# Modulated norm, causal low-rank attention, and a top-2 routed expert feed-forward

A Trainium2 kernel in raw Bass, and a series of changes to it. Each change is traced through the code, then its result is given.

The kernel runs in stages, each with its own queues drawn from DMA, tensor, scalar, vector and GpSimd, tied together by counting semaphores. In `attend` it walks 32 pairs of heads with 16 units each: `score` fills `p_s[h]`, `maximum` writes `scor` and `nmax`, `exponent` writes one of four `prob` slots, `normalise` scales it, `turn` transposes it into `p_t`, `take` copies that to `probT`, and `values` accumulates into `p_y`, which `result` copies to `yT`. These steps run several units apart on different queues, with 24 transpose rounds per pair. The stage `after` projects the attention output, adds the residual and routes each token group, while the expert weights load into `w_all` for `experts`; `combine` then gathers the expert rows. Reuse of a slot or PSUM bank is held by semaphore counts that name an earlier unit, pair, tile or group.

## The inputs

The reference program's inputs, by name, type and shape:

~~~text
L0_attn_x: float32 [4, 1024, 256]
L0_attn_w_kv_down: float32 [256, 128]
L0_attn_w_kv_up: float32 [128, 2048]
L0_attn_w_q: float32 [256, 1024]
L0_attn_w_out: float32 [1024, 256]
L0_ffn_Wg: float32 [256, 8]
L0_ffn_gamma: float32 [8, 256]
L0_ffn_beta: float32 [8, 256]
L0_ffn_W1: float32 [8, 256, 1024]
L0_ffn_b1: float32 [8, 1024]
L0_ffn_W2: float32 [8, 1024, 256]
L0_ffn_b2: float32 [8, 256]
L0_c: float32 [4, 256]
L0_wmod: float32 [256, 1536]
~~~

## The kernel

This version passes the check below. Parts that the changes do not touch are left out, as marked.

~~~python
from contextlib import ExitStack
import concourse.bass as bass
from concourse import mybir
ALU = mybir.AluOpType
ACT = mybir.ActivationFunctionType
AX_X = mybir.AxisListType.X
F32 = mybir.dt.float32
F32R = mybir.dt.float32r
BF16 = mybir.dt.bfloat16
I32 = mybir.dt.int32
U32 = mybir.dt.uint32
ds = bass.ds
P = 128
B, T, C = 4, 1024, 256
H, D = 16, 64
HD = H * D
R = 128
E, TOP, F = 8, 2, 1024
N = B * T
TILES = N // P
G = 4
GROUPS = TILES // G
GB = T // (G * P)
KC = C // P
FC = F // P
QT = T // P
PAIRS = H // 2
NP = B * PAIRS
SCALE = float(D) ** -0.5
EPS_LN = 1e-5
EPS_FFN = 1e-6
MASKED = -1e30
REGION = N + P
ET = (N * TOP) // P + E
ETP = ET
CH = 2 * E * KC + E * FC + B * KC
DMA = 16
def need(eng, sem, value):
    if isinstance(value, int) and value <= 0:
        return
    eng.wait_ge(sem, value)
def held(eng, sem, value, spot):
    need(eng, sem, value)
    if not isinstance(value, int):
        eng.memset(spot, 0.0)
def rounds(eng, body, count):
    body(0)
    with eng.Fori(1, count) as i:
        body(i)
# ... lines 50 to 62 left out
def chunks(i):
    width = P * (i + 1)
    out = []
    at = 0
    while at < width:
        w = min(512, max(256, width - at))
        out.append((at, w))
        at += w
    return out
def block_kernel(nc, x, wkd, wku, wq, wo, wg, gamma, beta, w1, b1, w2, b2, c, wmod, out):
    top = ExitStack()
    with top:
        def sb(name, shape, dt=F32, ctx=top):
            return ctx.enter_context(nc.sbuf_tensor(name, shape, dt))
        def ps(name, cols, ctx):
            return ctx.enter_context(nc.psum_tensor(name, [P, cols], F32))
        def sem(name):
            return top.enter_context(nc.semaphore(name))
        xf = x.rearrange("b t c -> (b t) c")
        outf = out.rearrange("b t c -> (b t) c")
        def dram(name, shape):
            return nc.dram_tensor(name, shape, F32, kind="Internal").ap()
# ... lines 85 to 136 left out
def setup(nc, sb, ps, sem, v):
    with ExitStack() as mem:
# ... lines 139 to 164 left out
        with nc.Block() as block:
# ... lines 166 to 206 left out
            def _(act):
                act.wait_ge(s_channels, 1)
                act.activation(eT[:, :], cT, ACT.Exp, scale=-1.0).then_inc(s_exp, 1)
# ... lines 210 to 229 left out
            def _(dve):
# ... lines 231 to 234 left out
                dve.wait_ge(s_link, link.inc(dve.tensor_scalar(dT[:, :], eT[:, :], 1.0, None, ALU.add)))
                dve.wait_ge(s_link, link.inc(dve.reciprocal(qT[:, :], dT[:, :])))
                dve.tensor_tensor(silu[:, :, :].rearrange("p b k -> p (b k)"), cT, qT[:, :], ALU.mult).then_inc(s_silu, 1)
                dve.wait_ge(s_const, 13)
# ... lines 239 to 258 left out
def before(nc, sb, ps, sem, xf, wkd, wku, v_d, hT, latT, ident, mhalf, mod_cols):
    with ExitStack() as mem:
# ... lines 261 to 289 left out
        with nc.Block() as block:
            @block.sync
            def _(sp):
                sp.dma_start(w_kd[:, :, :], wkd.rearrange("(k p) n -> p k n", p=P)).then_inc(w_in, DMA)
                sp.dma_start(w_v[:, :], wku[:, HD:2 * HD]).then_inc(w_in, DMA)
                def load(g):
                    need(sp, xhat_done, G * g)
                    sp.dma_start(xt[:, :, :], xf[ds(g * (G * P), G * P), :].rearrange("(j p) c -> p j c", p=P)).then_inc(x_in, DMA)
                def store(g):
                    for j in range(G):
                        k = j % 2
                        sp.wait_ge(v_lo, G * g + j + 1)
                        sp.wait_ge(v_hi, G * g + j + 1)
                        sp.dma_start(v_d[ds((g * G + j) * P, P), :], vt[:, k, :]).then_inc(v_out[k], DMA)
# ... lines 304 to 311 left out
            def _(pool):
                def body(g):
                    pool.wait_ge(var_ready, g + 1)
                    pool.tensor_tensor(rstd[:, :], ve[:, :], mhalf[:, :], ALU.pow).then_inc(rstd_ready, 1)
                rounds(pool, body, GROUPS)
            @block.vector
            def _(dve):
# ... lines 319 to 334 left out
                def body(g):
                    last = isinstance(g, int) and g == GROUPS - 1
                    dve.wait_ge(lat_done, g + 1)
                    need(dve, v_done, G * g)
                    need(dve, latT_done, g)
                    dve.tensor_copy(lat[:, :], p_l[:, :]).then_inc(lat_copied, 1)
                    if not last:
                        norm_stats(g + 1)
                    for j in range(G):
                        k = j % 2
                        dve.wait_ge(v_done, G * g + j + 1)
                        need(dve, v_out[k], DMA * (2 * g + j // 2))
                        dve.tensor_copy(vt[:, k, 0:512], p_v[k][:, 0:512]).then_inc(v_lo, 1)
                        if j == 1 and not last:
                            norm(g + 1)
                norm_stats(0)
                norm(0)
                rounds(dve, body, GROUPS - 1)
                body(GROUPS - 1)
            @block.tensor
            def _(pe):
                pe.wait_ge(w_in, 2 * DMA)
                def body(g):
                    need(pe, h_done, KC * g)
                    for j in range(G):
                        pe.wait_ge(xhat_done, G * g + j + 1)
                        for k in range(KC):
                            mm = pe.transpose(p_x[:, k * 512 + j * P:k * 512 + (j + 1) * P],
                                              xh[:, j, k * P:(k + 1) * P], ident[:, :])
                    mm.then_inc(xT_done, 1)
                    pe.wait_ge(h_done, KC * g + KC)
                    for k in range(KC):
                        mm = pe.matmul(p_l[:, :], w_kd[:, k, :], hT[:, k, ds(g * (G * P), G * P)],
                                       start=(k == 0), stop=(k == KC - 1))
                    mm.then_inc(lat_done, 1)
                    pe.wait_ge(lat_copied, g + 1)
                    for j in range(G):
                        k = j % 2
                        need(pe, v_lo, G * g + j - 1)
                        need(pe, v_hi, G * g + j - 1)
                        for h in range(2):
                            mm = pe.matmul(p_v[k][:, h * 512:(h + 1) * 512], lat[:, j * P:(j + 1) * P],
                                           w_v[:, h * 512:(h + 1) * 512], start=True, stop=True)
                        mm.then_inc(v_done, 1)
                rounds(pe, body, GROUPS)
            @block.scalar
            def _(act):
                def body(g):
                    act.wait_ge(xT_done, g + 1)
                    b = g // GB
                    for k in range(KC):
                        act.activation(hT[:, k, ds(g * (G * P), G * P)], p_x[:, k * 512:(k + 1) * 512], ACT.Identity,
                                       scale=mod_cols[:, 1, k, ds(b, 1)], bias=mod_cols[:, 0, k, ds(b, 1)]).then_inc(h_done, 1)
                    act.wait_ge(lat_copied, g + 1)
                    act.copy(latT[:, ds(g * (G * P), G * P)], lat[:, :]).then_inc(latT_done, 1)
                    for j in range(G):
                        k = j % 2
                        act.wait_ge(v_done, G * g + j + 1)
                        need(act, v_out[k], DMA * (2 * g + j // 2))
                        act.copy(vt[:, k, 512:HD], p_v[k][:, 512:HD]).then_inc(v_hi, 1)
                rounds(act, body, GROUPS)
UNITS = 2 * QT
BLOCKS = [u // 2 + 1 for u in range(UNITS)]
ROUNDS = [(n + 3) // 4 for n in BLOCKS]
FIRST_ROUND = [sum(ROUNDS[:u]) for u in range(UNITS + 1)]
NR = FIRST_ROUND[UNITS]
assert GROUPS == E
LAG = 3
PROJECT_AT = (3, 6, 9, 12)
def attend(nc, sb, ps, sem, wq, wku, v_d, y_d, hT, latT, ident, causal):
    with ExitStack() as mem:
        q_s = [sb(f"a_q{k}", [P, 2, T], F32R, ctx=mem) for k in range(2)]
        k_a = [sb(f"a_ka{k}", [P, 2, T], F32R, ctx=mem) for k in range(2)]
        k_b = [sb(f"a_kb{k}", [P, 2, T], F32R, ctx=mem) for k in range(2)]
        high = sb("a_high", [P, 2, T], F32R, ctx=mem)
        low = sb("a_low", [P, 2, T], F32R, ctx=mem)
        w_q = sb("a_wq", [P, 2, KC, P], ctx=mem)
        w_k = sb("a_wk", [R, 2, P], ctx=mem)
        vals = sb("a_v", [P, 2, QT, P], ctx=mem)
        prob = sb("a_p", [P, 4, T], ctx=mem)
        scor = sb("a_s", [P, 2, T], ctx=mem)
        probT = sb("a_pT", [P, 2, 2, QT, P], ctx=mem)
        yT = sb("a_yT", [P, 2, T], ctx=mem)
        nmax = sb("a_nmax", [P, 2, UNITS], ctx=mem)
        rsum = sb("a_rsum", [P, 2, UNITS], ctx=mem)
        rinv = sb("a_rinv", [P, 2, UNITS], ctx=mem)
        spot = sb("a_spot", [P, 1], ctx=mem)
        p_s = [ps(f"a_ps{k}", T, mem) for k in range(2)]
        p_t = [ps(f"a_pt{k}", 512, mem) for k in range(2)]
        p_y = ps("a_py", 512, mem)
        p_p = ps("a_pp", 512, mem)
        w_ready = [sem(f"a_w_ready{k}") for k in range(2)]
        v_ready = [sem(f"a_v_ready{k}") for k in range(2)]
        qk_ready = [sem(f"a_qk_ready{k}") for k in range(2)]
        y_out = [sem(f"a_y_out{k}") for k in range(2)]
        projected = sem("a_projected")
        high_done = sem("a_high_done")
        low_done = sem("a_low_done")
        s_done = sem("a_s_done")
        max_done = sem("a_max_done")
        exp_done = sem("a_exp_done")
        inv_done = sem("a_inv_done")
        norm_done = sem("a_norm_done")
        t_done = sem("a_t_done")
        pT_ready = sem("a_pT_ready")
        pv_done = sem("a_pv_done")
        y_copied = sem("a_y_copied")
        QK = 12 * DMA
        def both(eng, body):
            body(0, 0)
            body(1, 1)
            with eng.Fori(1, NP // 2 - 1) as m:
                body(2 * m, 0)
                body(2 * m + 1, 1)
            body(NP - 2, 0)
            body(NP - 1, 1)
        def half(n, k):
            return n // 2 if isinstance(n, int) else (n - k) // 2
        def column(n):
            return (n // PAIRS) * T
        with nc.Block() as block:
            @block.sync
            def _(sp):
# ... lines 458 to 462 left out
                def load_values(n, k):
                    p = n % PAIRS
                    need(sp, pv_done, QT * (n - 1))
                    sp.dma_start(vals[:, k, :, :], v_d[ds(column(n), T), ds(p * P, P)].rearrange("(j p) n -> p j n", p=P)).then_inc(v_ready[k], DMA)
                def lay_out(n, k):
# ... lines 468 to 484 left out
                def store(n, k):
                    sp.wait_ge(y_copied, QT * (n + 1))
                    sp.dma_start(y_d[ds(n, 1), :, :].rearrange("a p t -> (a p) t"), yT[:, k, :]).then_inc(y_out[k], DMA)
                def body(n, k):
                    last = isinstance(n, int) and n == NP - 1
                    if not last:
                        load_values(n + 1, 1 - k)
                    if not (isinstance(n, int) and n >= NP - 2):
                        load_weights(n + 2, k)
                    if not (isinstance(n, int) and n == 0):
                        store(n - 1, 1 - k)
                    if not last:
                        lay_out(n + 1, 1 - k)
                load_weights(0, 0)
# ... lines 499 to 501 left out
                both(sp, body)
                store(NP - 1, 1)
                for k in range(2):
                    sp.wait_ge(y_out[k], DMA * NP // 2)
            @block.tensor
            def _(pe):
                def project(n, k, r):
                    if r == 0:
                        pe.wait_ge(w_ready[k], 2 * DMA * (half(n, k) + 1))
                    need(pe, low_done, 4 * n + r)
                    at = column(n) + 512 * (r % 2)
                    if r < 2:
                        for kc in range(KC):
                            mm = pe.matmul(p_p[:, :], w_q[:, k, kc, :], hT[:, kc, ds(at, 512)],
                                           start=(kc == 0), stop=(kc == KC - 1))
                    else:
                        mm = pe.matmul(p_p[:, :], w_k[:, k, :], latT[:, ds(at, 512)], start=True, stop=True)
                    mm.then_inc(projected, 1)
                def score(n, k, u):
                    i, h = u // 2, u % 2
                    if u == 0:
                        pe.wait_ge(qk_ready[k], QK * (half(n, k) + 1))
                    for at, w in chunks(i):
                        for part, keys in enumerate((k_a[k], k_b[k])):
                            mm = pe.matmul(p_s[h][:, at:at + w], q_s[k][:, h, i * P:(i + 1) * P],
                                           keys[:, h, at:at + w], start=(part == 0), stop=(part == 1))
                    mm.then_inc(s_done, 1)
                def turn(n, u):
                    for r in range(ROUNDS[u]):
                        at = FIRST_ROUND[u] + r
                        if r or u % 2:
                            need(pe, pT_ready, NR * n + at - 1)
                        for j in range(4 * r, min(4 * r + 4, BLOCKS[u])):
                            mm = pe.transpose(p_t[at % 2][:, (j % 4) * P:(j % 4 + 1) * P],
                                              prob[:, u % 4, j * P:(j + 1) * P], ident[:, :])
                        mm.then_inc(t_done, 1)
                def values(n, k, i):
                    if i == 0:
                        pe.wait_ge(v_ready[k], DMA * (half(n, k) + 1))
                    pe.wait_ge(pT_ready, NR * n + FIRST_ROUND[2 * i + 2])
                    need(pe, y_copied, QT * n + i)
                    for j in range(i + 1):
                        for h in range(2):
                            mm = pe.matmul(p_y[h * D:(h + 1) * D, 0:P], vals[:, k, j, h * D:(h + 1) * D],
                                           probT[:, i % 2, h, j, :], start=(j == 0), stop=(j == i),
                                           skip_group_check=True)
                    mm.then_inc(pv_done, 1)
                def body(n, k):
                    first = isinstance(n, int) and n == 0
                    last = isinstance(n, int) and n == NP - 1
                    for u in range(UNITS):
                        if first and u < LAG:
                            need(pe, max_done, u - 1)
                        else:
                            pe.wait_ge(norm_done, UNITS * n + u - LAG + 1)
                        score(n, k, u)
                        if u % 2 == 1:
                            if u >= 5:
                                values(n, k, (u - 5) // 2)
                            elif not first:
                                values(n - 1, 1 - k, QT + (u - 5) // 2)
                        if u >= LAG:
                            turn(n, u - LAG)
                        elif not first:
                            turn(n - 1, UNITS + u - LAG)
                        if u in PROJECT_AT and not last:
                            project(n + 1, 1 - k, PROJECT_AT.index(u))
                for r in range(4):
                    project(0, 0, r)
                both(pe, body)
                pe.wait_ge(norm_done, UNITS * NP)
                turn(NP - 1, UNITS - 3)
                values(NP - 1, 1, QT - 2)
                turn(NP - 1, UNITS - 2)
                turn(NP - 1, UNITS - 1)
                values(NP - 1, 1, QT - 1)
            @block.scalar
            def _(act):
                def part_high(n, r):
                    act.wait_ge(projected, 4 * n + r + 1)
                    if r == 0:
                        need(act, qk_ready[1], QK * (n // 2)) if isinstance(n, int) and n % 2 == 0 else None
                    act.copy(high[:, r // 2, (r % 2) * 512:(r % 2 + 1) * 512], p_p[:, :]).then_inc(high_done, 1)
                def exponent(n, k, u):
                    w = BLOCKS[u] * P
                    act.wait_ge(max_done, UNITS * n + u + 1)
                    need(act, t_done, NR * n + FIRST_ROUND[u - 3] if u >= 4 else NR * (n - 1) + FIRST_ROUND[UNITS + u - 3])
                    act.activation(prob[:, u % 4, 0:w], scor[:, u % 2, 0:w], ACT.Exp, scale=-1.0,
                                   bias=nmax[:, k, u:u + 1], accum_out=rsum[:, k, u:u + 1]).then_inc(exp_done, 1)
                def take(n, u):
                    i, h = u // 2, u % 2
                    for r in range(ROUNDS[u]):
                        at = FIRST_ROUND[u] + r
                        act.wait_ge(t_done, NR * n + at + 1)
                        if r == 0:
                            need(act, pv_done, QT * n + i - 1)
                        blocks = min(4, BLOCKS[u] - 4 * r)
                        act.copy(probT[:, i % 2, h, 4 * r:4 * r + blocks, :].rearrange("p j c -> p (j c)"),
                                 p_t[at % 2][:, 0:blocks * P]).then_inc(pT_ready, 1)
                def body(n, k):
                    first = isinstance(n, int) and n == 0
                    last = isinstance(n, int) and n == NP - 1
                    for u in range(UNITS):
                        if u >= LAG:
                            take(n, u - LAG)
                        elif not first:
                            take(n - 1, UNITS + u - LAG)
                        exponent(n, k, u)
                        if u in PROJECT_AT and not last:
                            if u == PROJECT_AT[0]:
                                act.wait_ge(qk_ready[k], QK * (half(n, k) + 1))
                            part_high(n + 1, PROJECT_AT.index(u))
                for r in range(4):
                    part_high(0, r)
                both(act, body)
                take(NP - 1, UNITS - 3)
                take(NP - 1, UNITS - 2)
                take(NP - 1, UNITS - 1)
            @block.vector
            def _(dve):
                def part_low(n, r):
                    dve.wait_ge(high_done, 4 * n + r + 1)
                    col = slice((r % 2) * 512, (r % 2 + 1) * 512)
                    dve.tensor_tensor(low[:, r // 2, col], p_p[:, :], high[:, r // 2, col].bitcast(F32),
                                      ALU.subtract).then_inc(low_done, 1)
                def maximum(n, k, u):
                    i, h = u // 2, u % 2
                    w = BLOCKS[u] * P
                    held(dve, s_done, UNITS * n + u + 1, spot[:, :])
                    dve.tensor_tensor_reduce(out=scor[:, h, 0:w], in0=p_s[h][:, 0:w],
                                             in1=causal[:, T - w:T], scale=-SCALE, scalar=3e38,
                                             op0=ALU.add, op1=ALU.min,
                                             accum_out=nmax[:, k, u:u + 1]).then_inc(max_done, 1)
                def normalise(n, k, u):
                    w = BLOCKS[u] * P
                    dve.wait_ge(exp_done, UNITS * n + u + 1)
                    dve.reciprocal(rinv[:, k, u:u + 1], rsum[:, k, u:u + 1]).then_inc(inv_done, 1)
                    dve.wait_ge(inv_done, UNITS * n + u + 1)
                    dve.tensor_scalar(prob[:, u % 4, 0:w], prob[:, u % 4, 0:w], rinv[:, k, u:u + 1], None,
                                      ALU.mult).then_inc(norm_done, 1)
                def result(n, k, i):
                    dve.wait_ge(pv_done, QT * n + i + 1)
                    if i == 0:
                        need(dve, y_out[k], DMA * half(n, k))
                    dve.tensor_copy(yT[:, k, i * P:(i + 1) * P], p_y[:, 0:P]).then_inc(y_copied, 1)
                def body(n, k):
                    first = isinstance(n, int) and n == 0
                    last = isinstance(n, int) and n == NP - 1
                    for u in range(UNITS):
                        maximum(n, k, u)
                        if u >= 1:
                            normalise(n, k, u - 1)
                        elif not first:
                            normalise(n - 1, 1 - k, UNITS - 1)
                        if u % 2 == 0:
                            if u >= 6:
                                result(n, k, u // 2 - 3)
                            elif not first:
                                result(n - 1, 1 - k, QT + u // 2 - 3)
                        if u in PROJECT_AT and not last:
                            if u == PROJECT_AT[0]:
                                dve.wait_ge(qk_ready[k], QK * (half(n, k) + 1))
                            part_low(n + 1, PROJECT_AT.index(u))
                for r in range(4):
                    part_low(0, r)
                both(dve, body)
                normalise(NP - 1, 1, UNITS - 1)
                result(NP - 1, 1, QT - 3)
                result(NP - 1, 1, QT - 2)
                result(NP - 1, 1, QT - 1)
def after(nc, sb, ps, sem, xf, y_d, wo, wg, w1, w2, w_all, w_in, x1_d, h2_d, rows_d, ident, mhalf,
          before_me, ones_bf, iota_e, base_e, mod_bc, counts, best, chosen, place):
    with ExitStack() as mem:
        spot = sb("c_spot", [P, 1], ctx=mem)
        spot_p = sb("c_spot_p", [P, 1], ctx=mem)
        w_o = sb("c_wo", [P, PAIRS, C], ctx=mem)
        w_g = sb("c_wg", [P, KC, E], ctx=mem)
        y_t = sb("c_y", [P, 2, PAIRS, 2 * P], ctx=mem)
        xt = sb("c_x", [P, G, C], ctx=mem)
        x1 = sb("c_x1", [P, G, C], ctx=mem)
# ... lines 682 to 699 left out
        posu = sb("c_posu", [P, G * TOP], U32, ctx=mem)
        p_o = ps("c_po", G * C, mem)
        p_x = ps("c_px", KC * 512, mem)
        p_r = ps("c_pr", 512, mem)
        p_k = ps("c_pk", 512, mem)
        c_w = sem("c_w")
        y_in = [sem(f"c_y_in{i}") for i in range(2)]
        x_in = sem("c_x_in")
        o_done = sem("c_o_done")
        chain = sem("c_chain")
        var_ready = sem("c_var_ready")
        rstd_ready = sem("c_rstd_ready")
        x1_done = sem("c_x1_done")
        h2_done = sem("c_h2_done")
        x1_out = sem("c_x1_out")
# ... lines 715 to 723 left out
        LINKS = 42
        with nc.Block() as block:
            @block.sync
            def _(sp):
                sp.dma_start(w_o[:, :, :], wo.rearrange("(a p) n -> p a n", p=P)).then_inc(c_w, DMA)
                sp.dma_start(w_g[:, :, :], wg.rearrange("(k p) n -> p k n", p=P)).then_inc(c_w, DMA)
                def load(g):
                    b, half = g // GB, g % GB
                    for i in range(2):
                        need(sp, o_done, 2 * g - 1 + i)
                        sp.dma_start(y_t[:, i, :, :], y_d[ds(b * PAIRS, PAIRS), :, ds(half * (G * P) + i * 2 * P, 2 * P)]
                                     .rearrange("a p t -> p a t")).then_inc(y_in[i], DMA)
                    need(sp, x1_done, g)
                    sp.dma_start(xt[:, :, :], xf[ds(g * (G * P), G * P), :].rearrange("(j p) c -> p j c", p=P)).then_inc(x_in, DMA)
                def store(g):
                    sp.wait_ge(x1_done, g + 1)
                    sp.dma_start(x1_d[ds(g * (G * P), G * P), :].rearrange("(j p) c -> p j c", p=P), x1[:, :, :]).then_inc(x1_out, DMA)
                    sp.wait_ge(h2_done, g + 1)
                    sp.dma_start(h2_d[ds(g * (G * P), G * P), :].rearrange("(j p) c -> p j c", p=P), h2[:, :, :]).then_inc(h2_out, DMA)
                def load_expert(e):
                    sp.dma_start(w_all[:, ds(e, 1), 0:KC * F].rearrange("p a (k f) -> p (a k) f", k=KC),
                                 w1[ds(e, 1)].rearrange("a (k p) f -> p (a k) f", p=P)).then_inc(w_in, DMA)
                    sp.dma_start(w_all[:, ds(e, 1), KC * F:].rearrange("p a (k c) -> p (a k) c", k=FC),
                                 w2[ds(e, 1)].rearrange("a (k p) c -> p (a k) c", p=P)).then_inc(w_in, DMA)
                load(0)
                with sp.Fori(0, GROUPS - 1) as g:
                    load(g + 1)
                    load_expert(g)
                    store(g)
                load_expert(GROUPS - 1)
                store(GROUPS - 1)
                sp.wait_ge(x1_out, DMA * GROUPS)
                sp.wait_ge(h2_out, DMA * GROUPS)
            @block.gpsimd
            def _(pool):
                def body(g):
                    for n in range(2):
                        pool.wait_ge(var_ready, 2 * g + n + 1)
                        pool.tensor_tensor(rstd[:, n, :], ve[:, n, :], mhalf[:, :], ALU.pow).then_inc(rstd_ready, 1)
                    pool.wait_ge(pos_done, g + 1)
                    pool.wait_ge(xh_done, g + 1)
                    pool.tensor_tensor(spot_p[:, :], mhalf[:, 0:1], mhalf[:, 0:1], ALU.add)
                    for j in range(G):
                        for t in range(TOP):
                            a = j * TOP + t
                            pool.indirect_dma_start(rows_d[:, :], bass.IndirectOffsetOnAxis(ap=posu[:, a:a + 1], axis=0),
                                                    xh[:, j, :], None).then_inc(sent, DMA)
                rounds(pool, body, GROUPS)
                pool.wait_ge(sent, DMA * TOP * TILES)
            @block.tensor
            def _(pe):
                pe.wait_ge(c_w, 2 * DMA)
                def project(g, i):
                    pe.wait_ge(y_in[i], DMA * (g + 1))
                    need(pe, x1_done, g)
                    for j in range(2):
                        for a in range(PAIRS):
                            mm = pe.matmul(p_o[:, (2 * i + j) * C:(2 * i + j + 1) * C], y_t[:, i, a, j * P:(j + 1) * P],
                                           w_o[:, a, :], start=(a == 0), stop=(a == PAIRS - 1))
                    mm.then_inc(o_done, 1)
                def body(g):
                    last = isinstance(g, int) and g == GROUPS - 1
                    if not last:
                        project(g + 1, 0)
                    pe.wait_ge(h2_done, g + 1)
                    need(pe, hT_copied, g * KC)
                    for j in range(G):
                        for k in range(KC):
                            mm = pe.transpose(p_x[:, k * 512 + j * P:k * 512 + (j + 1) * P],
                                              h2[:, j, k * P:(k + 1) * P], ident[:, :])
                    mm.then_inc(hT_done, 1)
                    if not last:
                        project(g + 1, 1)
                    pe.wait_ge(hT_copied, g * KC + KC)
                    for j in range(G):
                        for k in range(KC):
                            mm = pe.matmul(p_r[:, j * E:(j + 1) * E], h2T[:, k, j * P:(j + 1) * P], w_g[:, k, :],
                                           start=(k == 0), stop=(k == KC - 1))
                    mm.then_inc(r_done, 1)
                    pe.wait_ge(mark_done, g + 1)
                    for j in range(G):
                        pe.matmul(p_k[:, j * E:(j + 1) * E], before_me[:, :], mark[:, j, :], start=True, stop=False)
                        for i in range(j):
                            pe.matmul(p_k[:, j * E:(j + 1) * E], ones_bf[:, :], mark[:, i, :], start=False, stop=False)
                        mm = pe.matmul(p_k[:, j * E:(j + 1) * E], ones_bf[:, :], counts[:, :], start=False, stop=True)
                    mm.then_inc(rank_done, 1)
                project(0, 0)
                project(0, 1)
                rounds(pe, body, GROUPS - 1)
                body(GROUPS - 1)
            @block.scalar
            def _(act):
                def body(g):
                    act.wait_ge(hT_done, g + 1)
                    need(act, r_done, g)
                    for k in range(KC):
                        act.copy(h2T[:, k, :], p_x[:, k * 512:(k + 1) * 512]).then_inc(hT_copied, 1)
                rounds(act, body, GROUPS)
            @block.vector
            def _(dve):
                def body(g):
# ... lines 825 to 828 left out
                    def all_tiles(make, before_plain=True):
                        for j in range(G):
                            at = links.inc(make(j))
                        if before_plain:
                            dve.wait_ge(chain, at)
                        else:
                            held(dve, chain, at, spot[:, :])
                    def rows_of(w):
                        return over(mod_bc[:, ds(b, 1), w, :].rearrange("p a c -> p (a c)"), 1, G)
                    def two(w):
                        return over(mod_bc[:, ds(b, 1), w, :].rearrange("p a c -> p (a c)"), 1, 2)
                    def norm_stats(n, src, eps):
# ... lines 841 to 843 left out
                        dve.wait_ge(rstd_ready, 2 * g + n + 1)
                    dve.wait_ge(o_done, 2 * g + 2)
                    dve.wait_ge(x_in, DMA * (g + 1))
                    need(dve, x1_out, DMA * g)
                    for i in range(2):
                        link(dve.tensor_tensor(xn[:, 2 * i:2 * i + 2, :], p_o[:, i * 512:(i + 1) * 512].rearrange("p (j c) -> p j c", c=C),
                                               two(0), ALU.mult))
                    dve.tensor_tensor(x1[:, :, :], xn[:, :, :], xt[:, :, :], ALU.add).then_inc(x1_done, 1)
                    dve.wait_ge(x1_done, g + 1)
                    norm_stats(0, x1, EPS_LN)
                    all_tiles(lambda j: dve.tensor_scalar(xn[:, j, :], x1[:, j, :], mv[:, 0, j, 0:1], rstd[:, 0, j:j + 1],
# ... lines 855 to 865 left out
                    dve.wait_ge(r_done, g + 1)
                    held(dve, chain, links.inc(dve.tensor_copy(sc[:, :, :], p_r[:, 0:G * E].rearrange("p (j e) -> p j e", e=E))),
                         spot[:, :])
                    all_tiles(lambda j: dve.max(m8[:, j, :], sc[:, j, :]), False)
                    all_tiles(lambda j: dve.max_index(i8[:, j, :], m8[:, j, :], sc[:, j, :]))
# ... lines 871 to 885 left out
                    dve.tensor_copy(posu[:, :], pos[:, :, :].rearrange("p j t -> p (j t)")).then_inc(pos_done, 1)
                    assert links.k == LINKS, links.k
                rounds(dve, body, GROUPS)
def plan(nc, sb, ps, sem, rows_d, ones_bf, counts, zeros, base_e, part, iota_t, steps, tri8,
         best, chosen, place, gate, plan_e, plan_r, gather_at):
    with ExitStack() as mem:
# ... lines 892 to 920 left out
        with nc.Block() as block:
            @block.tensor
            def _(pe):
                pe.matmul(p_n[:, 0:E], ones_bf[:, :], counts[:, :], start=True, stop=True).then_inc(n_done, 1)
            @block.scalar
            def _(act):
                act.wait_ge(gap_done, 1)
                act.activation(eg[:, :], gap[:, :], ACT.Exp).then_inc(eg_done, 1)
# ... lines 929 to 936 left out
            def _(dve):
# ... lines 938 to 973 left out
                link(dve.tensor_tensor(gate[:, :, 2], gate[:, :, 0], gate[:, :, 1], ALU.add))
def experts(nc, sb, ps, sem, w_all, w_in, rows_d, eo_d, b2, ident, bias1, norm_g, norm_b,
            plan_e, plan_r):
    with ExitStack() as mem:
# ... lines 978 to 998 left out
        y_out = [sem(f"e_y_out{k}") for k in range(2)]
        def tiles(eng, body):
            body(0, 0)
            body(1, 1)
# ... lines 1003 to 1005 left out
        def half(j, k):
            return j // 2 if isinstance(j, int) else (j - k) // 2
        with nc.Block() as block:
# ... lines 1009 to 1012 left out
                def body(j, k):
                    need(sp, xT_done, j - 1)
                    row = sp.value_load(plan_r[0:1, ds(j, 1)], min_val=0, max_val=E * REGION - P)
                    sp.dma_start(xg[:, k, :], rows_d[ds(row, P), :]).then_inc(x_in[k], DMA)
                tiles(sp, body)
            @block.gpsimd
            def _(pool):
                def body(j, k):
                    pool.wait_ge(y_done, j + 1)
                    pool.dma_start(eo_d[ds(j * P, P), :], yo[:, k, :]).then_inc(y_out[k], DMA)
                tiles(pool, body)
                for k in range(2):
                    pool.wait_ge(y_out[k], DMA * ET // 2)
            @block.tensor
            def _(pe):
                pe.wait_ge(w_in, 2 * E * DMA)
                def turn_x(j, k):
                    pe.wait_ge(x_in[k], DMA * (half(j, k) + 1))
# ... lines 1031 to 1033 left out
                    mm.then_inc(xT_done, 1)
                def first(j):
                    e = pe.value_load(plan_e[0:1, ds(j, 1)], min_val=0, max_val=E - 1)
                    pe.wait_ge(xT_ready, KC * (j + 1))
# ... lines 1038 to 1053 left out
                def second(j):
# ... lines 1055 to 1058 left out
                    for f in range(FC):
                        mm = pe.matmul(p_o[:, 0:C], hT[:, f, :],
                                       w_all[:, ds(e, 1), KC * F + f * C:KC * F + (f + 1) * C].rearrange("p a n -> p (a n)"),
                                       start=(f == 0), stop=(f == FC - 1))
                    mm.then_inc(o_done, 1)
                turn_x(0, 0)
                first(0)
                turn_x(1, 1)
                turn_h(0)
                def body(j, k):
                    first(j)
                    if not (isinstance(j, int) and j == ET - 1):
                        turn_x(j + 1, 1 - k)
                    second(j - 1)
                    turn_h(j)
# ... lines 1074 to 1082 left out
                def body(j, k):
                    for q in range(2):
                        act.wait_ge(h_done, 2 * j + q + 1)
                        need(act, hT_done, 2 * (j - 1) + q + 1)
                        act.copy(hr[:, q * 512:(q + 1) * 512], p_h[:, q * 512:(q + 1) * 512]).then_inc(h_copied, 1)
                    e = act.value_load(plan_e[0:1, ds(j, 1)], min_val=0, max_val=E - 1)
                    act.wait_ge(hT_done, 2 * j + 1)
                    need(act, o_done, j)
                    for f in range(4):
                        act.activation(hT[:, f, :], p_t[0][:, f * P:(f + 1) * P], ACT.Relu,
                                       bias=bias1[:, ds(e, 1), f], scale=1.0).then_inc(hT_lo, 1)
                tiles(act, body)
            @block.vector
            def _(dve):
# ... lines 1097 to 1104 left out
                def finish(j, k):
                    e = dve.value_load(plan_e[0:1, ds(j, 1)], min_val=0, max_val=E - 1)
                    dve.wait_ge(o_done, j + 1)
                    need(dve, y_out[k], DMA * half(j, k))
                    dve.tensor_tensor(yo[:, k, :], p_o[:, 0:C], b2_bc[:, ds(e, 1), :].rearrange("p a c -> p (a c)"),
# ... lines 1110 to 1120 left out
                def body(j, k):
                    if not (isinstance(j, int) and j == ET - 1):
                        start_x(j + 1, 1 - k)
                    finish(j - 1, 1 - k)
                    hidden(j)
# ... lines 1126 to 1132 left out
def combine(nc, sb, sem, eo_d, x1_d, h2_d, outf, mod_bc, gate, gather_at):
    with ExitStack() as mem:
# ... lines 1135 to 1148 left out
        LINKS = 3 * G + 1
# ... lines 1150 to 1155 left out
        def half(g, k):
            return g // 2 if isinstance(g, int) else (g - k) // 2
        with nc.Block() as block:
            @block.gpsimd
            def _(pool):
                def body(g, k):
                    pool.wait_ge(at_ready, g + 1)
                    need(pool, res_done, g - 1)
                    need(pool, carried, g)
                    pool.tensor_tensor(spot_p[:, :], gate[:, 0, 0:1], gate[:, 0, 0:1], ALU.add).then_inc(carried, 1)
                    for j in range(G):
                        for t in range(TOP):
                            a = j * TOP + t
                            pool.indirect_dma_start(rows[:, k, j, t, :], None, eo_d[:, :],
                                                    bass.IndirectOffsetOnAxis(ap=at_now[:, k, a:a + 1], axis=0)).then_inc(rows_in[k], DMA)
                groups(pool, body)
# ... lines 1172 to 1175 left out
                def body(g, k):
                    need(sp, res_done, g - 1)
                    sp.dma_start(x1[:, k, :, :], x1_d[tokens(g), :].rearrange("(j p) c -> p j c", p=P)).then_inc(x_in[k], DMA)
                    sp.dma_start(h2[:, k, :, :], h2_d[tokens(g), :].rearrange("(j p) c -> p j c", p=P)).then_inc(x_in[k], DMA)
                groups(sp, body)
            @block.scalar
            def _(act):
                def body(g, k):
                    act.wait_ge(res_done, g + 1)
                    act.dma_start(outf[ds(g * (G * P), G * P), :].rearrange("(j p) c -> p j c", p=P), res[:, k, :, :]).then_inc(stored[k], DMA)
                groups(act, body)
                for k in range(2):
                    act.wait_ge(stored[k], DMA * GROUPS // 2)
            @block.vector
            def _(dve):
# ... lines 1191 to 1193 left out
                def body(g, k):
                    b = g // GB
                    if not (isinstance(g, int) and g >= GROUPS - 1):
                        where(g + 1, 1 - k)
                    dve.wait_ge(rows_in[k], DMA * G * TOP * (half(g, k) + 1))
                    dve.wait_ge(x_in[k], 2 * DMA * (half(g, k) + 1))
                    need(dve, stored[k], DMA * half(g, k))
                    need(dve, res_done, g)
                    links = Tally(chain, g, LINKS)
                    for j in range(G):
                        at = links.inc(dve.tensor_scalar(acc[:, j, :], rows[:, k, j, 0, :], gate[:, ds(g * G + j, 1), 0], None, ALU.mult))
                    dve.wait_ge(chain, at)
                    for j in range(G):
                        at = links.inc(dve.scalar_tensor_tensor(out=acc[:, j, :], in0=rows[:, k, j, 1, :],
                                                                scalar=gate[:, ds(g * G + j, 1), 1], in1=acc[:, j, :],
                                                                op0=ALU.mult, op1=ALU.add))
                    dve.wait_ge(chain, at)
                    for j in range(G):
                        at = links.inc(dve.scalar_tensor_tensor(out=acc[:, j, :], in0=h2[:, k, j, :],
                                                                scalar=gate[:, ds(g * G + j, 1), 2], in1=acc[:, j, :],
                                                                op0=ALU.mult, op1=ALU.add))
                    dve.wait_ge(chain, at)
                    gb = over(mod_bc[:, ds(b, 1), 3, :].rearrange("p a c -> p (a c)"), 1, G)
                    dve.wait_ge(chain, links.inc(dve.tensor_tensor(acc[:, :, :], acc[:, :, :], gb, ALU.mult)))
                    dve.tensor_tensor(res[:, k, :, :], acc[:, :, :], x1[:, k, :, :], ALU.add).then_inc(res_done, 1)
# ... lines 1219 to 1226 left out
_INS = ['L0_attn_x', 'L0_attn_w_kv_down', 'L0_attn_w_kv_up', 'L0_attn_w_q', 'L0_attn_w_out', 'L0_ffn_Wg',
        'L0_ffn_gamma', 'L0_ffn_beta', 'L0_ffn_W1', 'L0_ffn_b1', 'L0_ffn_W2', 'L0_ffn_b2', 'L0_c', 'L0_wmod']
_OUTS = [((B, T, C), 'float32')]
def kernel(**inputs):
# ... lines 1231 to 1236 left out
    for name in _INS:
        a = _np.ascontiguousarray(inputs[name])
        arrays[f"in_{name}_dram"] = a
        args.append(nc.dram_tensor(f"in_{name}_dram", a.shape, _mybir.dt.from_np(a.dtype), kind="ExternalInput").ap())
    for i, (shape, dtype) in enumerate(_OUTS):
        dt = _mybir.dt.from_np(_np.dtype(dtype))
        args.append(nc.dram_tensor(f"out_{i}_dram", shape, dt, kind="ExternalOutput").ap())
# ... lines 1244 to 1248 left out
~~~

## The check

Each version is built for the chip and then run in the instruction-level simulator with its race detector on. The run must end, and the outputs must be finite and agree with the reference within bounds. A version can fail by a data race (a PSUM bank conflict among them), a semaphore race, a deadlock, NaN or inf, wrong values, a read of memory that it has not written, or a refusal by the build. The simulator fills memory that was never written with NaN and refuses most reads of bytes that still belong to an earlier tile.

## Change 1, to the kernel above

~~~diff
--- before.py
+++ after.py
@@ -398,7 +398,6 @@
 ROUNDS = [(n + 3) // 4 for n in BLOCKS]
 FIRST_ROUND = [sum(ROUNDS[:u]) for u in range(UNITS + 1)]
 NR = FIRST_ROUND[UNITS]
-assert GROUPS == E
 LAG = 3
 PROJECT_AT = (3, 6, 9, 12)
 def attend(nc, sb, ps, sem, wq, wku, v_d, y_d, hT, latT, ident, causal):
@@ -521,16 +520,17 @@
                     i, h = u // 2, u % 2
                     if u == 0:
                         pe.wait_ge(qk_ready[k], QK * (half(n, k) + 1))
+                    need(pe, max_done, UNITS * n + u - 1)
                     for at, w in chunks(i):
                         for part, keys in enumerate((k_a[k], k_b[k])):
                             mm = pe.matmul(p_s[h][:, at:at + w], q_s[k][:, h, i * P:(i + 1) * P],
                                            keys[:, h, at:at + w], start=(part == 0), stop=(part == 1))
                     mm.then_inc(s_done, 1)
                 def turn(n, u):
+                    pe.wait_ge(norm_done, UNITS * n + u + 1)
                     for r in range(ROUNDS[u]):
                         at = FIRST_ROUND[u] + r
-                        if r or u % 2:
-                            need(pe, pT_ready, NR * n + at - 1)
+                        need(pe, pT_ready, NR * n + at - 1)
                         for j in range(4 * r, min(4 * r + 4, BLOCKS[u])):
                             mm = pe.transpose(p_t[at % 2][:, (j % 4) * P:(j % 4 + 1) * P],
                                               prob[:, u % 4, j * P:(j + 1) * P], ident[:, :])
@@ -550,29 +550,24 @@
                     first = isinstance(n, int) and n == 0
                     last = isinstance(n, int) and n == NP - 1
                     for u in range(UNITS):
-                        if first and u < LAG:
-                            need(pe, max_done, u - 1)
-                        else:
-                            pe.wait_ge(norm_done, UNITS * n + u - LAG + 1)
                         score(n, k, u)
+                        if u >= LAG:
+                            turn(n, u - LAG)
+                        elif not first:
+                            turn(n - 1, UNITS + u - LAG)
                         if u % 2 == 1:
                             if u >= 5:
                                 values(n, k, (u - 5) // 2)
                             elif not first:
                                 values(n - 1, 1 - k, QT + (u - 5) // 2)
-                        if u >= LAG:
-                            turn(n, u - LAG)
-                        elif not first:
-                            turn(n - 1, UNITS + u - LAG)
                         if u in PROJECT_AT and not last:
                             project(n + 1, 1 - k, PROJECT_AT.index(u))
                 for r in range(4):
                     project(0, 0, r)
                 both(pe, body)
-                pe.wait_ge(norm_done, UNITS * NP)
                 turn(NP - 1, UNITS - 3)
+                turn(NP - 1, UNITS - 2)
                 values(NP - 1, 1, QT - 2)
-                turn(NP - 1, UNITS - 2)
                 turn(NP - 1, UNITS - 1)
                 values(NP - 1, 1, QT - 1)
             @block.scalar
@@ -740,17 +735,15 @@
                     sp.dma_start(x1_d[ds(g * (G * P), G * P), :].rearrange("(j p) c -> p j c", p=P), x1[:, :, :]).then_inc(x1_out, DMA)
                     sp.wait_ge(h2_done, g + 1)
                     sp.dma_start(h2_d[ds(g * (G * P), G * P), :].rearrange("(j p) c -> p j c", p=P), h2[:, :, :]).then_inc(h2_out, DMA)
-                def load_expert(e):
-                    sp.dma_start(w_all[:, ds(e, 1), 0:KC * F].rearrange("p a (k f) -> p (a k) f", k=KC),
-                                 w1[ds(e, 1)].rearrange("a (k p) f -> p (a k) f", p=P)).then_inc(w_in, DMA)
-                    sp.dma_start(w_all[:, ds(e, 1), KC * F:].rearrange("p a (k c) -> p (a k) c", k=FC),
-                                 w2[ds(e, 1)].rearrange("a (k p) c -> p (a k) c", p=P)).then_inc(w_in, DMA)
                 load(0)
+                for e in range(E):
+                    sp.dma_start(w_all[:, e, 0:KC * F].rearrange("p (k f) -> p k f", k=KC),
+                                 w1[e].rearrange("(k p) f -> p k f", p=P)).then_inc(w_in, DMA)
+                    sp.dma_start(w_all[:, e, KC * F:].rearrange("p (k c) -> p k c", k=FC),
+                                 w2[e].rearrange("(k p) c -> p k c", p=P)).then_inc(w_in, DMA)
                 with sp.Fori(0, GROUPS - 1) as g:
                     load(g + 1)
-                    load_expert(g)
                     store(g)
-                load_expert(GROUPS - 1)
                 store(GROUPS - 1)
                 sp.wait_ge(x1_out, DMA * GROUPS)
                 sp.wait_ge(h2_out, DMA * GROUPS)
~~~

In attend, score now waits on max_done and turn on norm_done, with turn issued before values, while after queues all expert weight loads into w_all ahead of its loop and an assert goes. Two things are to be checked: whether every pT_ready and norm_done count the reordered tensor queue awaits is reachable, and whether the early w_all loads leave the w_in total and the later loads and stores correct.

`turn(n, u - LAG)` first asks `norm_done` for 16n + u - 2. The vector queue signals that in its unit u - 2, behind `maximum` u - 2, which needs only score u - 2. The `pT_ready` wait `NR * n + at - 1` reaches back two rounds, no further forward than the last round of unit u - 4. Those transposes were issued in tensor unit u - 1, and `take` of u - 4 stands in scalar unit u - 1 behind exponent u - 2. `values` at odd u asks for rounds through unit u - 4, the same take. `score` asks for 16n + u - 1 maxima, so unit u - 2 has been read out of `p_s[h]`. Every count rests on work issued earlier.

The unrolled loop issues two DMAs for each of 8 experts, 16 × 16 = 256, and `experts` waits for `2 * E * DMA` = 256. Each writes its own half of `w_all[:, e, ...]`, and no printed line of `after` reads `w_all`. `load(g + 1)` and `store(g)` keep their waits on `o_done`, `x1_done` and `h2_done`, which these DMAs never increment. The loads no longer run once per group, so the assert guards nothing.

Verdict: it passes the check.

Result: the version passed the check.

## Change 2, to the kernel above

~~~diff
--- before.py
+++ after.py
@@ -521,16 +521,17 @@
                     i, h = u // 2, u % 2
                     if u == 0:
                         pe.wait_ge(qk_ready[k], QK * (half(n, k) + 1))
+                    need(pe, max_done, UNITS * n + u - 1)
                     for at, w in chunks(i):
                         for part, keys in enumerate((k_a[k], k_b[k])):
                             mm = pe.matmul(p_s[h][:, at:at + w], q_s[k][:, h, i * P:(i + 1) * P],
                                            keys[:, h, at:at + w], start=(part == 0), stop=(part == 1))
                     mm.then_inc(s_done, 1)
                 def turn(n, u):
+                    pe.wait_ge(norm_done, UNITS * n + u + 1)
                     for r in range(ROUNDS[u]):
                         at = FIRST_ROUND[u] + r
-                        if r or u % 2:
-                            need(pe, pT_ready, NR * n + at - 1)
+                        need(pe, pT_ready, NR * n + at - 1)
                         for j in range(4 * r, min(4 * r + 4, BLOCKS[u])):
                             mm = pe.transpose(p_t[at % 2][:, (j % 4) * P:(j % 4 + 1) * P],
                                               prob[:, u % 4, j * P:(j + 1) * P], ident[:, :])
@@ -550,29 +551,24 @@
                     first = isinstance(n, int) and n == 0
                     last = isinstance(n, int) and n == NP - 1
                     for u in range(UNITS):
-                        if first and u < LAG:
-                            need(pe, max_done, u - 1)
-                        else:
-                            pe.wait_ge(norm_done, UNITS * n + u - LAG + 1)
                         score(n, k, u)
+                        if u >= LAG:
+                            turn(n, u - LAG)
+                        elif not first:
+                            turn(n - 1, UNITS + u - LAG)
                         if u % 2 == 1:
                             if u >= 5:
                                 values(n, k, (u - 5) // 2)
                             elif not first:
                                 values(n - 1, 1 - k, QT + (u - 5) // 2)
-                        if u >= LAG:
-                            turn(n, u - LAG)
-                        elif not first:
-                            turn(n - 1, UNITS + u - LAG)
                         if u in PROJECT_AT and not last:
                             project(n + 1, 1 - k, PROJECT_AT.index(u))
                 for r in range(4):
                     project(0, 0, r)
                 both(pe, body)
-                pe.wait_ge(norm_done, UNITS * NP)
                 turn(NP - 1, UNITS - 3)
+                turn(NP - 1, UNITS - 2)
                 values(NP - 1, 1, QT - 2)
-                turn(NP - 1, UNITS - 2)
                 turn(NP - 1, UNITS - 1)
                 values(NP - 1, 1, QT - 1)
             @block.scalar
@@ -648,11 +644,11 @@
                     first = isinstance(n, int) and n == 0
                     last = isinstance(n, int) and n == NP - 1
                     for u in range(UNITS):
+                        if u >= 2:
+                            normalise(n, k, u - 2)
+                        elif not first:
+                            normalise(n - 1, 1 - k, UNITS + u - 2)
                         maximum(n, k, u)
-                        if u >= 1:
-                            normalise(n, k, u - 1)
-                        elif not first:
-                            normalise(n - 1, 1 - k, UNITS - 1)
                         if u % 2 == 0:
                             if u >= 6:
                                 result(n, k, u // 2 - 3)
@@ -665,6 +661,7 @@
                 for r in range(4):
                     part_low(0, r)
                 both(dve, body)
+                normalise(NP - 1, 1, UNITS - 2)
                 normalise(NP - 1, 1, UNITS - 1)
                 result(NP - 1, 1, QT - 3)
                 result(NP - 1, 1, QT - 2)
@@ -773,18 +770,21 @@
             @block.tensor
             def _(pe):
                 pe.wait_ge(c_w, 2 * DMA)
-                def project(g, i):
-                    pe.wait_ge(y_in[i], DMA * (g + 1))
-                    need(pe, x1_done, g)
-                    for j in range(2):
+                def project(g, tiles):
+                    for j in tiles:
+                        if j % 2 == 0:
+                            pe.wait_ge(y_in[j // 2], DMA * (g + 1))
+                        if j == 0:
+                            need(pe, x1_done, g)
                         for a in range(PAIRS):
-                            mm = pe.matmul(p_o[:, (2 * i + j) * C:(2 * i + j + 1) * C], y_t[:, i, a, j * P:(j + 1) * P],
+                            mm = pe.matmul(p_o[:, j * C:(j + 1) * C], y_t[:, j // 2, a, (j % 2) * P:(j % 2 + 1) * P],
                                            w_o[:, a, :], start=(a == 0), stop=(a == PAIRS - 1))
-                    mm.then_inc(o_done, 1)
+                        if j % 2 == 1:
+                            mm.then_inc(o_done, 1)
                 def body(g):
                     last = isinstance(g, int) and g == GROUPS - 1
                     if not last:
-                        project(g + 1, 0)
+                        project(g + 1, (0, 1))
                     pe.wait_ge(h2_done, g + 1)
                     need(pe, hT_copied, g * KC)
                     for j in range(G):
@@ -792,14 +792,14 @@
                             mm = pe.transpose(p_x[:, k * 512 + j * P:k * 512 + (j + 1) * P],
                                               h2[:, j, k * P:(k + 1) * P], ident[:, :])
                     mm.then_inc(hT_done, 1)
-                    if not last:
-                        project(g + 1, 1)
                     pe.wait_ge(hT_copied, g * KC + KC)
                     for j in range(G):
                         for k in range(KC):
                             mm = pe.matmul(p_r[:, j * E:(j + 1) * E], h2T[:, k, j * P:(j + 1) * P], w_g[:, k, :],
                                            start=(k == 0), stop=(k == KC - 1))
                     mm.then_inc(r_done, 1)
+                    if not last:
+                        project(g + 1, (2,))
                     pe.wait_ge(mark_done, g + 1)
                     for j in range(G):
                         pe.matmul(p_k[:, j * E:(j + 1) * E], before_me[:, :], mark[:, j, :], start=True, stop=False)
@@ -807,8 +807,9 @@
                             pe.matmul(p_k[:, j * E:(j + 1) * E], ones_bf[:, :], mark[:, i, :], start=False, stop=False)
                         mm = pe.matmul(p_k[:, j * E:(j + 1) * E], ones_bf[:, :], counts[:, :], start=False, stop=True)
                     mm.then_inc(rank_done, 1)
-                project(0, 0)
-                project(0, 1)
+                    if not last:
+                        project(g + 1, (3,))
+                project(0, range(G))
                 rounds(pe, body, GROUPS - 1)
                 body(GROUPS - 1)
             @block.scalar
~~~

The change moves score and turn waits inside those functions, issues turn before values, runs normalise two units late ahead of maximum, and splits after's project by tile. Two things are to be checked: whether maximum overwrites scor[:, h] only after exponent has read it two units earlier, and whether the split project keeps p_o and y_t protected by x1_done, y_in and o_done.

`exponent` reads `scor[:, u % 2, 0:w]` and `maximum` writes `scor[:, h, 0:w]` with h = u % 2, so the earlier reader is unit u - 2. `normalise(n, k, u - 2)` now stands directly ahead of `maximum(n, k, u)` and first waits `exp_done` for 16n + u - 1, the completion of that exponent. At u = 0 and 1 it names units 14 and 15 of the previous pair, counts 16n - 1 and 16n. The slot is free. `turn` of u - 3 finds its normalise in vector unit u - 1, which needs no later score than u - 1.

`project(g + 1, (0, 1))` waits `x1_done` for g + 1 at tile 0, and tiles 1 to 3 stand behind it on the same queue, so group g's `p_o` has been consumed. `y_in` is awaited at tiles 0 and 2; tile 3 follows the second wait. `o_done` rises after tiles 1 and 3, still two per group. So `2 * g - 1 + i` in `load` frees each half of `y_t` only when read, and the vector queue's `2 * g + 2` still means four finished tiles.

Verdict: it passes the check.

Result: the version passed the check.

## Change 3, on top of change 2

~~~diff
--- before.py
+++ after.py
@@ -418,7 +418,6 @@
         nmax = sb("a_nmax", [P, 2, UNITS], ctx=mem)
         rsum = sb("a_rsum", [P, 2, UNITS], ctx=mem)
         rinv = sb("a_rinv", [P, 2, UNITS], ctx=mem)
-        spot = sb("a_spot", [P, 1], ctx=mem)
         p_s = [ps(f"a_ps{k}", T, mem) for k in range(2)]
         p_t = [ps(f"a_pt{k}", 512, mem) for k in range(2)]
         p_y = ps("a_py", 512, mem)
@@ -623,15 +622,15 @@
                 def maximum(n, k, u):
                     i, h = u // 2, u % 2
                     w = BLOCKS[u] * P
-                    held(dve, s_done, UNITS * n + u + 1, spot[:, :])
                     dve.tensor_tensor_reduce(out=scor[:, h, 0:w], in0=p_s[h][:, 0:w],
                                              in1=causal[:, T - w:T], scale=-SCALE, scalar=3e38,
                                              op0=ALU.add, op1=ALU.min,
                                              accum_out=nmax[:, k, u:u + 1]).then_inc(max_done, 1)
+                def invert(n, k, u):
+                    dve.wait_ge(exp_done, UNITS * n + u + 1)
+                    dve.reciprocal(rinv[:, k, u:u + 1], rsum[:, k, u:u + 1]).then_inc(inv_done, 1)
                 def normalise(n, k, u):
                     w = BLOCKS[u] * P
-                    dve.wait_ge(exp_done, UNITS * n + u + 1)
-                    dve.reciprocal(rinv[:, k, u:u + 1], rsum[:, k, u:u + 1]).then_inc(inv_done, 1)
                     dve.wait_ge(inv_done, UNITS * n + u + 1)
                     dve.tensor_scalar(prob[:, u % 4, 0:w], prob[:, u % 4, 0:w], rinv[:, k, u:u + 1], None,
                                       ALU.mult).then_inc(norm_done, 1)
@@ -644,11 +643,17 @@
                     first = isinstance(n, int) and n == 0
                     last = isinstance(n, int) and n == NP - 1
                     for u in range(UNITS):
+                        dve.wait_ge(s_done, UNITS * n + u + 1)
                         if u >= 2:
+                            invert(n, k, u - 2)
+                            maximum(n, k, u)
                             normalise(n, k, u - 2)
-                        elif not first:
+                        elif first:
+                            maximum(n, k, u)
+                        else:
+                            invert(n - 1, 1 - k, UNITS + u - 2)
+                            maximum(n, k, u)
                             normalise(n - 1, 1 - k, UNITS + u - 2)
-                        maximum(n, k, u)
                         if u % 2 == 0:
                             if u >= 6:
                                 result(n, k, u // 2 - 3)
@@ -661,8 +666,9 @@
                 for r in range(4):
                     part_low(0, r)
                 both(dve, body)
-                normalise(NP - 1, 1, UNITS - 2)
-                normalise(NP - 1, 1, UNITS - 1)
+                for u in (UNITS - 2, UNITS - 1):
+                    invert(NP - 1, 1, u)
+                    normalise(NP - 1, 1, u)
                 result(NP - 1, 1, QT - 3)
                 result(NP - 1, 1, QT - 2)
                 result(NP - 1, 1, QT - 1)
~~~

The change splits normalise into invert and normalise, places maximum between them, and replaces the held wait and its spot memset by an s_done wait at the top of each unit. Two things are to be checked: whether that wait still orders maximum's read of p_s[h] after score has written it, and whether invert's exp_done wait protects scor[:, h] from being overwritten too early.

The last matmul of `score` increments `s_done` once per unit, 16 per pair, so 16n + u + 1 needs unit u. The Trainium skill's page "TensorE: Matmul & The Clock Gate" states that matmuls complete in program order, so the unit's other chunks are then finished as well. The wait opens every vector unit with no branch around it, and `maximum` stands behind it on an in-order queue, so `p_s[h]` is read after its writer. The wait is reachable: score u asks for `max_done` 16n + u - 1, and the turn ahead of it is of unit u - 4, normalised in vector unit u - 2.

`invert(n, k, u - 2)` waits `exp_done` for 16n + u - 1, which is exponent u - 2, the last reader of `scor[:, h]`. `maximum` is issued behind that wait; at u = 0 and 1 the call names units 14 and 15 of the previous pair, and the first pair has no earlier reader. `normalise` still waits `inv_done` 16n + u - 1 before reading `rinv`, and `maximum` touches neither `rinv` nor `prob`.

Verdict: it passes the check.

Result: the version passed the check.

## Change 4, on top of change 1

~~~diff
--- before.py
+++ after.py
@@ -597,11 +597,11 @@
                     first = isinstance(n, int) and n == 0
                     last = isinstance(n, int) and n == NP - 1
                     for u in range(UNITS):
-                        if u >= LAG:
-                            take(n, u - LAG)
+                        exponent(n, k, u)
+                        if u >= 2:
+                            take(n, u - 2)
                         elif not first:
-                            take(n - 1, UNITS + u - LAG)
-                        exponent(n, k, u)
+                            take(n - 1, UNITS + u - 2)
                         if u in PROJECT_AT and not last:
                             if u == PROJECT_AT[0]:
                                 act.wait_ge(qk_ready[k], QK * (half(n, k) + 1))
@@ -609,7 +609,6 @@
                 for r in range(4):
                     part_high(0, r)
                 both(act, body)
-                take(NP - 1, UNITS - 3)
                 take(NP - 1, UNITS - 2)
                 take(NP - 1, UNITS - 1)
             @block.vector
~~~

The scalar queue now runs exponent before take in each unit, and take handles the unit two back instead of LAG back. Two things are to be checked: whether take's t_done wait can always be met by a tensor queue that still turns at LAG, and whether exponent writes prob[:, u % 4] only after turn has read the unit four back.

`take(n, u - 2)` in scalar unit u needs the rounds of unit u - 2, which the tensor queue issues in its unit u + 1, behind score u + 1. That score asks for `max_done` 16n + u, which is maximum u - 1. The turn asks for `norm_done` 16n + u - 1: vector unit u - 1 runs that normalise, and exponent u - 2 is already behind the scalar queue. Its `pT_ready` counts reach no further than the last round of unit u - 3, taken in scalar unit u - 1. At u = 15 the next score belongs to pair n + 1, whose last `part_high` was issued in scalar unit 12. Nothing behind the take is needed, so the wait is met. The two closing takes finish units 14 and 15.

`exponent` writes `prob[:, u % 4, 0:w]`, last read by turn u - 4. Its wait `NR * n + FIRST_ROUND[u - 3]` counts exactly the rounds of units 0 to u - 4; for u below 4, `FIRST_ROUND[UNITS + u - 3]` of the previous pair runs through unit 12 + u. The slot has been read before it is written.

Verdict: it passes the check.

Result: the version passed the check.

## Change 5, on top of change 1

~~~diff
--- before.py
+++ after.py
@@ -551,21 +551,20 @@
                     last = isinstance(n, int) and n == NP - 1
                     for u in range(UNITS):
                         score(n, k, u)
-                        if u >= LAG:
-                            turn(n, u - LAG)
+                        if u >= 2:
+                            turn(n, u - 2)
                         elif not first:
-                            turn(n - 1, UNITS + u - LAG)
-                        if u % 2 == 1:
-                            if u >= 5:
-                                values(n, k, (u - 5) // 2)
+                            turn(n - 1, UNITS + u - 2)
+                        if u % 2 == 0:
+                            if u >= 4:
+                                values(n, k, u // 2 - 2)
                             elif not first:
-                                values(n - 1, 1 - k, QT + (u - 5) // 2)
+                                values(n - 1, 1 - k, QT + u // 2 - 2)
                         if u in PROJECT_AT and not last:
                             project(n + 1, 1 - k, PROJECT_AT.index(u))
                 for r in range(4):
                     project(0, 0, r)
                 both(pe, body)
-                turn(NP - 1, UNITS - 3)
                 turn(NP - 1, UNITS - 2)
                 values(NP - 1, 1, QT - 2)
                 turn(NP - 1, UNITS - 1)
~~~

The tensor queue now turns the unit two back instead of LAG back and issues values on even units, one unit earlier. Two things are to be checked: whether turn's norm_done and pT_ready waits can be met with take still at LAG, and whether the y_copied wait in values can be met by result, which runs at its old place on even units.

`turn(n, u - 2)` asks `norm_done` for 16n + u - 1. Vector unit u - 1 gives it behind `maximum` u - 1, whose score was issued one unit earlier, and exponent u - 2 waits for `maximum` u - 2 and for turns through unit u - 6. The `pT_ready` count reaches back two rounds, at the furthest to the last round of unit u - 3. `take(n, u - 3)` heads scalar unit u, behind exponent u - 1 and ahead of exponent u, and its transposes were issued in tensor unit u - 1. Both waits rest on earlier work.

`values` runs at even u with i = u/2 - 2 and asks `y_copied` for 8n + i, which is result i - 1. The vector queue runs it in even unit 2(i - 1) + 6 = u. Ahead of it there stand `maximum` u, whose score opens the same tensor unit, and `normalise` u - 1. Its `pv_done` 8n + i comes from values i - 1 in tensor unit u - 2. At u = 0 and 2, values 6 and 7 of the previous pair meet results 5 and 6 alike. The closing calls pair values 6 and 7 with results 5 and 6.

Verdict: it passes the check.

Result: the version passed the check.

## Change 6, on top of change 3

~~~diff
--- before.py
+++ after.py
@@ -418,6 +418,7 @@
         nmax = sb("a_nmax", [P, 2, UNITS], ctx=mem)
         rsum = sb("a_rsum", [P, 2, UNITS], ctx=mem)
         rinv = sb("a_rinv", [P, 2, UNITS], ctx=mem)
+        spot = sb("a_spot", [P, 1], ctx=mem)
         p_s = [ps(f"a_ps{k}", T, mem) for k in range(2)]
         p_t = [ps(f"a_pt{k}", 512, mem) for k in range(2)]
         p_y = ps("a_py", 512, mem)
@@ -622,6 +623,7 @@
                 def maximum(n, k, u):
                     i, h = u // 2, u % 2
                     w = BLOCKS[u] * P
+                    held(dve, s_done, UNITS * n + u + 1, spot[:, :])
                     dve.tensor_tensor_reduce(out=scor[:, h, 0:w], in0=p_s[h][:, 0:w],
                                              in1=causal[:, T - w:T], scale=-SCALE, scalar=3e38,
                                              op0=ALU.add, op1=ALU.min,
@@ -643,7 +645,6 @@
                     first = isinstance(n, int) and n == 0
                     last = isinstance(n, int) and n == NP - 1
                     for u in range(UNITS):
-                        dve.wait_ge(s_done, UNITS * n + u + 1)
                         if u >= 2:
                             invert(n, k, u - 2)
                             maximum(n, k, u)
~~~

The change restores spot and the held wait on s_done inside maximum, and drops the s_done wait that opened each unit. Two things are to be checked: whether maximum reads p_s[h] only after score has signalled s_done for that unit, and whether invert, now issued ahead of the s_done wait, has exp_done and rsum of its own unit without depending on that later wait.

`held` waits `s_done` for 16n + u + 1 ahead of the reduce on an in-order queue, so `p_s[h]` is read after score u has signalled.

`invert(n, k, u - 2)` has its own wait, `exp_done` 16n + u - 1. Exponent u - 2 writes `rsum` for that unit and rests on maximum u - 2, so the later `s_done` wait is not needed.

With n a loop value, `held` also runs `eng.memset(spot, 0.0)` on the same `[P, 1]` tensor in every unit. For units 0 and 1 the vector order is: reciprocal of unit 14, memset, reduce 0, wait `inv_done` 16n - 1, scale, result 5, wait `exp_done` 16n, reciprocal of unit 15, wait `s_done` 16n + 2, memset. `inv_done` 16n - 1 vouches for the reciprocal ahead of the first memset. `exp_done` 16n, and score 1 through `max_done` 16n, answer to maximum 15 of the previous pair. Result 5's `pv_done` comes from tensor unit 15 of the previous pair, whose waits ask for no vector work of this pair. No wait shows the first memset finished, so two writes of `spot` race. Both write 0.0 and no printed line of `attend` reads it; a chip's output would not change.

Verdict: it fails with a data race.

Result: the version failed with a data race.

~~~text
RaceCondition: Single-core race (core 0)
WRITE(a_spot) without proper synchronization with prior op WRITE(a_spot) which is DVE instruction #318, but this WRITE is only synchronized with DVE instructions through #317.
Prior Instruction I-4026 : DVE Memset wait:S[a_s_done]>=R[DVE_tmp_4023] out=[dt.float32@a_spot_set:[[1, 128], [1, 1]]] mode=Const constant=0 
Current Instruction I-4043 : DVE Memset wait:S[a_s_done]>=R[DVE_tmp_4040] out=[dt.float32@a_spot_set:[[1, 128], [1, 1]]] mode=Const constant=0 
~~~

## Change 7, on top of change 1

~~~diff
--- before.py
+++ after.py
@@ -649,10 +649,10 @@
                         elif not first:
                             normalise(n - 1, 1 - k, UNITS - 1)
                         if u % 2 == 0:
-                            if u >= 6:
-                                result(n, k, u // 2 - 3)
+                            if u >= 4:
+                                result(n, k, u // 2 - 2)
                             elif not first:
-                                result(n - 1, 1 - k, QT + u // 2 - 3)
+                                result(n - 1, 1 - k, QT + u // 2 - 2)
                         if u in PROJECT_AT and not last:
                             if u == PROJECT_AT[0]:
                                 dve.wait_ge(qk_ready[k], QK * (half(n, k) + 1))
@@ -661,7 +661,6 @@
                     part_low(0, r)
                 both(dve, body)
                 normalise(NP - 1, 1, UNITS - 1)
-                result(NP - 1, 1, QT - 3)
                 result(NP - 1, 1, QT - 2)
                 result(NP - 1, 1, QT - 1)
 def after(nc, sb, ps, sem, xf, y_d, wo, wg, w1, w2, w_all, w_in, x1_d, h2_d, rows_d, ident, mhalf,
~~~

The vector queue now calls result for each i one even unit earlier, and the closing sequence drops one result call. Two things are to be checked: whether result's pv_done wait can be met when the tensor queue issues that values call in its following unit, and whether every p_y block is still copied into yT once, in order, across pair boundaries and at the end.

`result(n, k, i)` now stands in vector unit v = 2i + 4, while values i is issued in tensor unit v + 1. Ahead of it there, score v + 1 asks for `max_done` 16n + v, maximum v - 1, and turn v - 2 asks for normalise v - 2, run in vector unit v - 1. Both precede the blocked result. The rounds that turn and values need run through unit v - 3, and `take` of v - 3 heads scalar unit v, behind exponent v - 1. The `y_copied` count 8n + i is result i - 1, in vector unit v - 2. A project in tensor unit v needs only an earlier `part_low`. So `pv_done` is reached while the vector queue waits.

Units 4, 6, ..., 14 copy blocks 0 to 5; units 0 and 2 of the next pair copy 6 and 7; the two closing calls do that for the last pair. That is eight copies per pair, in order. Values i + 1 waits `y_copied` 8n + i + 1 before it overwrites `p_y`. The last values call finds `normalise(NP - 1, 1, UNITS - 1)` ahead of result 6, so its turn of unit 15 can proceed.

Verdict: it passes the check.

Result: the version passed the check.
